# A change to a kernel

A Trainium2 kernel in raw Bass. Each change is traced through the code before it is run; then its result is given, and at the end why.

## The inputs

The reference program's inputs, by name, type and shape:

~~~text
x: float32 [3125, 128]
src: int32 [53125]
dst: int32 [53125]
L0_gnn_W: float32 [128, 128]
L0_gnn_b: float32 [128]
L0_gnn_gamma: float32 [128]
L0_gnn_beta: float32 [128]
L1_gnn_gcn_w: float32 [128, 128]
L1_gnn_gcn_b: float32 [128]
L1_gnn_gat_w: float32 [128, 256]
L1_gnn_att_src: float32 [2, 128]
L1_gnn_att_dst: float32 [2, 128]
L1_gnn_gat_b: float32 [128]
L1_gnn_ln_gamma: float32 [128]
L1_gnn_ln_beta: float32 [128]
L2_gnn_W: float32 [5, 256, 256]
L2_gnn_w_ih: float32 [768, 256]
L2_gnn_w_hh: float32 [768, 256]
L2_gnn_b_ih: float32 [768]
L2_gnn_b_hh: float32 [768]
L2_gnn_l0_w: float32 [256, 384]
L2_gnn_l0_b: float32 [256]
L2_gnn_l1_w: float32 [128, 256]
L2_gnn_l1_b: float32 [128]
L3_gnn_W_map: float32 [128, 128]
L3_gnn_b_map: float32 [128]
L3_gnn_W1: float32 [128, 64]
L3_gnn_att_src1: float32 [8, 8]
L3_gnn_att_dst1: float32 [8, 8]
L3_gnn_b1: float32 [64]
L3_gnn_W2: float32 [64, 128]
L3_gnn_att_src2: float32 [1, 128]
L3_gnn_att_dst2: float32 [1, 128]
L3_gnn_b2: float32 [128]
~~~

## The kernel

This version passes the check below. Parts that the changes do not touch are left out, as marked.

~~~python
from contextlib import ExitStack
import numpy as np
import concourse.bass as bass
from concourse import mybir
F32 = mybir.dt.float32
BF16 = mybir.dt.bfloat16
I32 = mybir.dt.int32
F16 = mybir.dt.float16
ALU = mybir.AluOpType
ACT = mybir.ActivationFunctionType
AX = mybir.AxisListType
P = 128
N = 3125
E = 53125
D = 128
NT = -(-N // P)
NP = NT * P
# ... lines 18 to 21 left out
ER = ET * P // EPR
ETR = EPR // P
REAL = ET + NT - 1
KJ = 8
KP = 59
STEPS = KP * KJ
HEADS = 8
ROWS = 64 + HEADS
SUMS = ROWS + HEADS + 1
EG = 11
BIG = 1e30
NEG = 0.2
EPS = 1e-5
S2 = 256
LAYERS = 5
W = 16
NW = 196
ND = NW * W
ROW = NT * W
# ... lines 41 to 43 left out
BK = 101
BJ = 4
BP = BK * BJ
HALF = BP // 2
# ... lines 48 to 54 stand in the diff
GT = 3
NGC = 8
assert REAL % EG == 0 and REAL % 4 == 0 and ER * EPR == ET * P and REAL - KP < STEPS - KP < REAL
assert ND >= N and BP > BSTEPS and NMC * MC == ND and 2 * HALF == BP
class Chain:
    def __init__(self, nc, name):
        self.nc, self.name = nc, name
        self.done = nc.alloc_semaphore(name + "_done")
        self.landed = nc.alloc_semaphore(name + "_landed")
        self.fetched = nc.alloc_semaphore(name + "_fetched")
# ... lines 65 to 68 left out
    def together(self):
        return _Together(self)
# ... lines 71 to 74 left out
    def op(self, engine, build):
        self._queue(engine, build, 0)
    def dma(self, engine, out, in_):
        self._queue(engine, lambda e: e.dma_start(out, in_), 1)
# ... lines 79 to 101 left out
            def _(e):
                emit(e, queues["p"])
            @block.tensor
            def _(e):
                emit(e, queues["t"])
            @block.vector
            def _(e):
                emit(e, queues["v"])
            @block.scalar
            def _(e):
                emit(e, queues["a"])
            @block.sync
            def _(e):
                emit(e, queues["s"])
                for c in chains:
                    wait(e, c, c.counts, (0, 0, 0))
# ... lines 118 to 126 left out
def half_way(lo, hi):
    return lo + 4 * ((hi - lo + 4) // 8)
# ... lines 129 to 132 left out
class EdgeTables:
    def __init__(self, k, st, ps):
        nc = k.nc
        self.k, self.ps = k, ps
        sb = lambda name, shape, dt=F32: k.sb("tables_" + name, shape, dt, st)
        self.si, self.di, self.pi, self.ni = (sb(w, [ER, EPR], I32) for w in ("src", "dst", "prev", "next"))
        self.pack = sb("pack", [ER, ETR, 4, P])
        self.first, self.first_f = sb("first", [ER, ETR], I32), sb("first_f", [ER, ETR])
# ... lines 141 to 145 left out
        self.tile_i = sb("tile_i", [KP, KJ], I32)
# ... lines 147 to 153 left out
        self.drawn, self.loaded, self.made, self.stored, self.counted, self.fetched, self.kept, self.turned, self.taken = (
            nc.alloc_semaphore("tables_" + n) for n in (
                "drawn", "loaded", "made", "stored", "counted", "fetched", "kept", "turned", "taken"))
    def gpsimd(self, e):
        small = dict(allow_small_or_imprecise_dtypes=True)
# ... lines 159 to 188 left out
        k, ps, made = self.k, self.ps, self.made
# ... lines 190 to 241 left out
        k, ps = self.k, self.ps
# ... lines 243 to 250 left out
        k, ps = self.k, self.ps
# ... lines 252 to 256 left out
        ps = self.ps
# ... lines 258 to 265 left out
    def tensor_turn(self, e):
        ps, ident = self.ps, self.k.ident
        e.wait_ge(self.made, 17)
        for n, t in enumerate((self.rows[:, :, 0:P], self.place_r, self.valid_r, self.last_r)):
            for j in range(KJ):
                mm = e.transpose(ps[:, n, KP * j:KP * (j + 1)], t[:, j, :], ident[0:KP, 0:KP])
            mm.then_inc(self.turned, 1)
# ... lines 273 to 275 left out
        mm.then_inc(self.turned, 1)
class Kernel:
    def __init__(self, nc, ins, out):
        self.nc, self.ins, self.out = nc, ins, out
        self.stack = ExitStack()
        self.count = 0
# ... lines 282 to 289 stand in the diff
        return stack.enter_context(self.nc.psum_tensor(self.name("psum"), list(shape), F32))
    def constants(self):
        sb = self.sb
        self.ident = sb("ident", [P, P])
        self.iota = sb("iota", [P, P])
# ... lines 295 to 309 stand in the diff
        self.edge_scratch = self.dram("edge_scratch", [ET, 4 * P])
        c = self.c = Chain(self.nc, "c")
        self.lanes = ((Chain(self.nc, "low"), 0, SPLIT), (Chain(self.nc, "high"), SPLIT, NT))
        with c.together():
            c.op("p", lambda e: e.memset(self.ident[:], 0.0))
            c.op("p", lambda e: e.iota(self.iota[:], [[1, P]], base=0, channel_multiplier=0,
                                       allow_small_or_imprecise_dtypes=True))
            c.op("p", lambda e: e.iota(self.pidx[:], [[1, 1]], base=0, channel_multiplier=1,
# ... lines 318 to 324 stand in the diff
                                                fill=1.0, base=0, pattern=[[-1, P]], channel_multiplier=1))
            c.op("v", lambda e: e.memset(self.live[0:LAST, :], 1.0))
# ... lines 327 to 332 stand in the diff
        st = ExitStack()
        keyt, lowt = self.sb("keyt", [P, 2, BP], F32, st), self.sb("lowt", [P, 2, BP], F32, st)
        keep_r, dest_r = self.sb("keep_r", [1, BP], I32, st), self.sb("dest_r", [1, BP], I32, st)
        seam_r = self.sb("seam_r", [1, 2], I32, st)
        node = self.sb("node", [P, NT], F32, st)
        tile_i, before = self.sb("node_tile", [P, NT], I32, st), self.sb("node_before", [P, NT], F32, st)
        scale, shift = self.sb("scale", [P, NT], F32, st), self.sb("shift", [P, NT], F32, st)
# ... lines 340 to 351 stand in the diff
        src, dst = self.ins["src"], self.ins["dst"]
        whole, rest = E // EPR, E % EPR
# ... lines 354 to 356 left out
        first, first_f = sb("first", [ER, 2], I32), sb("first_f", [ER, 2])
# ... lines 358 to 363 left out
        tile_i = sb("tile_i", [BK, BJ], I32)
# ... lines 365 to 369 left out
        (loaded, stored, fetched, counted, made, turned, taken) = (nc.alloc_semaphore("pairs_" + n) for n in (
            "loaded", "stored", "fetched", "counted", "made", "turned", "taken"))
        drawn = nc.alloc_semaphore("pairs_drawn")
        node, node_tile, before, dst_rows = nodes
        scale, shift = norm
# ... lines 375 to 380 left out
        numbered, spread, compared, tiled, normed, rooted, listed = (nc.alloc_semaphore("nodes_" + n) for n in (
            "numbered", "spread", "compared", "tiled", "normed", "rooted", "listed"))
        flat = ps[:].rearrange("p b n -> p (b n)")
        many = lambda ap: ap.rearrange("(a b) -> a b", b=EPR)
        one = lambda ap: ap.rearrange("(a b) -> a b", a=1)
        with nc.Block() as block:
            @block.gpsimd
            def _(e):
# ... lines 389 to 397 left out
                e.wait_ge(stored, 16)
# ... lines 399 to 403 left out
            def _(e):
                e.wait_ge(made, 1)
                e.dma_start(si[0:whole, :], many(src[0:whole * EPR])).then_inc(loaded, 16)
                e.dma_start(di[0:whole, :], many(dst[0:whole * EPR])).then_inc(loaded, 16)
                e.dma_start(si[whole:whole + 1, 0:rest], one(src[whole * EPR:E])).then_inc(loaded, 16)
                e.dma_start(di[whole:whole + 1, 0:rest], one(dst[whole * EPR:E])).then_inc(loaded, 16)
                e.wait_ge(made, 2)
# ... lines 411 to 416 stand in the diff
                e.memset(one_bf[:], 1.0)
                e.memset(si[:], 0)
                e.memset(di[:], NP).then_inc(made, 1)
                e.wait_ge(loaded, 64)
# ... lines 421 to 424 left out
                e.tensor_scalar(first[:], di[:, 0:EPR:SE], 4, None, ALU.arith_shift_right).then_inc(made, 1)
# ... lines 426 to 428 left out
                e.tensor_copy(first_f[:], first[:]).then_inc(made, 1)
# ... lines 430 to 507 left out
            def _(e):
                e.wait_ge(fetched, 16 * BJ)
                e.copy(src_i[:], rows[:, :, 0:SE]).then_inc(taken, 1)
                e.wait_ge(made, 18)
                e.copy(low_f[:], low_i[:]).then_inc(taken, 1)
                e.wait_ge(made, 19)
                e.copy(high_f[:], high_i[:]).then_inc(taken, 1)
                e.wait_ge(normed, 4)
                e.sqrt(scale[:], scale[:]).then_inc(rooted, 1)
                e.wait_ge(turned, 2)
                e.copy(lowt[:], ps[:, 4:6, 0:BP])
            @block.tensor
            def _(e):
# ... lines 521 to 538 left out
                mm.then_inc(turned, 1)
                e.wait_ge(taken, 2)
                for h in range(2):
                    for j in range(BJ):
                        mm = e.transpose(ps[:, 4 + h, BK * j:BK * (j + 1)], low_f[:, j, h * P:(h + 1) * P],
# ... lines 544 to 550 stand in the diff
        low = self.sb("count_low", [P, HRING, 2, P], F16, st)
        stage = self.sb("count_stage", [P, SRING, ROW], F16, st)
        seam = self.sb("count_seam", [P, 2, ROW], F16, st)
        pick = self.sb("count_pick", [P, 2 * P], F16, st)
        hots, made, evicted, again, mended = (nc.alloc_semaphore("counts_" + n) for n in (
            "hots", "made", "evicted", "again", "mended"))
        stored = [nc.alloc_semaphore(f"counts_stored{s}") for s in range(SRING)]
        adj = self.adj.rearrange("p w n -> p (w n)")
        order = [s * HALF + i for i in range(HALF) for s in range(2) if s * HALF + i < BSTEPS]
        top = (NW + SPARE - 1) * ROW
        node, node_tile, before, dst_rows = nodes
        scale, shift = norm
        near = self.sb("node_near", [P, NT, SE], F32, st)
        less = self.sb("node_less", [P, DG, SE], BF16, st)
        until, after = self.sb("node_until", [P, NT], F32, st), self.sb("node_after", [P, NT], F32, st)
        step_on = self.sb("node_step_on", [P, 2, P], F32, st)
# ... lines 567 to 572 stand in the diff
                for t in range(NT):
                    e.indirect_dma_start(out=near[:, t, :], out_offset=None, in_=dst_rows,
                                         in_offset=bass.IndirectOffsetOnAxis(ap=node_tile[:, t:t + 1], axis=0)
                                         ).then_inc(brought, 16)
            @block.vector
            def _(e):
                def degrees(at):
                    n, half = divmod(at, 2)
                    if n < parts and half == 0:
                        if n == 0:
                            e.wait_ge(brought, 16 * NT)
                        else:
                            e.wait_ge(summed, n)
# ... lines 586 to 620 left out
            def _(e):
                regs = [e.alloc_register(self.name("keep_reg")) for _ in range(4)]
                for j, k in enumerate(order):
# ... lines 624 to 628 left out
                    if j >= CRING:
                        e.wait_ge(evicted, j - CRING + 1)
                    if j == 110 + 8 * (2 * parts + 1):
# ... lines 632 to 637 stand in the diff
                        e.wait_ge(evicted, j - 1)
                        mm = e.matmul(ps[:, j % CRING, 0:ROW], pick[:, bass.ds(at[j % 4], P)], stage[:, (j - 2) % SRING, :],
# ... lines 640 to 642 left out
                own = e.snap(regs[0], min_val=0, max_val=P)
# ... lines 644 to 651 left out
            def _(e):
                for j in range(BSTEPS):
                    s = j % SRING
                    e.wait_ge(made, j + 1)
# ... lines 656 to 661 stand in the diff
                e.wait_ge(degree, 2)
                e.sqrt(self.dinv[:], self.dinv[:])
                e.wait_ge(made, BSTEPS + 1)
                e.copy(seam[:, 1, :], ps[:, 0, 0:ROW]).then_inc(evicted, 1)
            @block.sync
            def _(e):
                regs = [e.alloc_register(self.name("dest_reg")) for _ in range(4)]
                for j in range(BSTEPS):
                    s = j % SRING
                    if j % 4 == 0:
                        e.load(regs, dest_r[0:1, j:j + 4])
# ... lines 673 to 678 stand in the diff
                own = e.snap(regs[0], min_val=0, max_val=(NW - 1) * ROW)
                e.dma_start(seam[:, 0, :], adj[:, bass.ds(own, ROW)]).then_inc(again, 16)
                e.wait_ge(evicted, BSTEPS + 1)
                e.dma_start(adj[:, bass.ds(own, ROW)], seam[:, 1, :]).then_inc(mended, 16)
# ... lines 683 to 686 left out
    def dense_gcn(self, ps, own, out, bias):
        nc = self.nc
        st = ExitStack()
        parts = self.sb("gcn_parts", [P, NT, 3, D], BF16, st)
        cols = self.sb("gcn_adj", [P, 2, MC // W, ROW], F16, st)
        sums = self.sb("gcn_sums", [P, 2, MC], F32, st)
        grp = 5
        near, far, agg, summed, turned, added, ended = (nc.alloc_semaphore(self.name("gcn_" + n)) for n in (
            "near", "far", "agg", "summed", "turned", "added", "ended"))
        loaded = [nc.alloc_semaphore(self.name(f"gcn_loaded{s}")) for s in range(2)]
# ... lines 697 to 700 left out
            def _(e):
                for c, (lo, hi) in enumerate(spans):
                    if c >= 2:
                        e.wait_ge(agg, c - 1)
                    e.dma_start(cols[:, c % 2, 0:(hi - lo) // W, :], self.adj[:, lo // W:hi // W, :]).then_inc(loaded[c % 2], 16)
            @block.scalar
            def _(e):
                for n in range(NT // grp):
                    at = slice(n * grp, (n + 1) * grp)
                    e.copy(parts[:, at, 0, :], own[:, at, :]).then_inc(near, 1)
                for n in range(NT // grp):
                    at = slice(n * grp, (n + 1) * grp)
                    e.wait_ge(far, n + 1)
                    e.copy(parts[:, at, 1, :], own[:, at, :]).then_inc(near, 1)
                for c, (lo, hi) in enumerate(spans):
                    e.wait_ge(agg, c + 1)
                    if c >= 2:
                        e.wait_ge(turned, c - 1)
                    e.copy(sums[:, c % 2, 0:hi - lo], ps[:, c % 2, 0:hi - lo]).then_inc(summed, 1)
# ... lines 720 to 741 left out
                def turn(c):
                    e.wait_ge(summed, c + 1)
                    if c >= 2:
                        e.wait_ge(added, c - 1)
                    for q, (t, p) in enumerate(tiles[c]):
                        mm = e.transpose(ps[0:p, 2 + c % 2, q * P:(q + 1) * P], sums[:, c % 2, q * P:q * P + p], self.ident[:])
                    mm.then_inc(turned, 1)
# ... lines 749 to 765 left out
        (low, _, _), (high, _, _) = self.lanes
        low.run(high, *others)
    def to_features(self, ps, h, ht, width=D):
        flat = ps[:].rearrange("p b n -> p (b n)")
        for c, lo, hi in self.lanes:
            def turn(e, lo=lo, hi=hi):
                for t in range(lo, hi):
                    last = e.transpose(flat[0:width, t * P:(t + 1) * P], h[:, t, :], self.ident[:])
                return last
            c.op("t", turn)
            mid = half_way(lo, hi)
            with c.together():
                for engine, t0, t1 in (("v", lo, mid), ("a", mid, hi)):
                    at = slice(t0 * P, t1 * P)
                    c.op(engine, lambda e, engine=engine, at=at:
                         (e.copy if engine == "a" else e.tensor_copy)(ht[0:width, at], flat[0:width, at]))
    def layer_norm(self, st, x, d, gamma=None, beta=None):
        stats = self.sb("stats", [P, NT, 6], F32, st)
        both = self.sb("mean_var", [P, NT, 2], F32, st)
        scale, shift = self.sb("scale", [P, NT], F32, st), self.sb("shift", [P, NT], F32, st)
        for c, lo, hi in self.lanes:
# ... lines 787 to 814 left out
    def row(self, name, st, parts=P):
# ... lines 816 to 821 left out
    def columns(self, name, st):
        v = self.ins[name]
        t = self.sb(name, [P, v.shape[0] // P], F32, st)
        for j in range(v.shape[0] // P):
            self.c.dma("s", t[:, j:j + 1], v[j * P:(j + 1) * P].rearrange("(p a) -> p a", a=1))
        return t
    def matrix(self, name, st):
        v = self.ins[name]
        k, w = v.shape
        if k <= P:
            t = self.sb(name, [k, w], F32, st)
            self.c.dma("s", t[:], v)
        else:
            t = self.sb(name, [P, k // P, w], F32, st)
            for j in range(k // P):
                self.c.dma("s", t[:, j, :], v[j * P:(j + 1) * P, :])
        return t
    def gcn(self, h, weight, bias, out):
        c = self.c
        st = ExitStack()
        ps = self.psum(st)
# ... lines 843 to 846 left out
        own = self.sb("own", [P, NT, D], F32, st)
        ht = self.sb("ht", [P, NP], F32, inner)
        c.run()
        self.to_features(ps, h, ht)
        flat = ps[:].rearrange("p b n -> p (b n)")[:, 0:NP].rearrange("p (t w) -> p t w", w=D)
        for lane, lo, hi in self.lanes:
# ... lines 853 to 884 left out
        st = ExitStack()
        w, wa, _ = weights
# ... lines 887 to 894 left out
        ps = self.psum(st)
# ... lines 896 to 900 left out
        flat = ps[:].rearrange("p b n -> p (b n)")
# ... lines 902 to 923 left out
        for lane, lo, hi in self.lanes:
# ... lines 925 to 953 left out
        heads = hx[:, :, 0:64].rearrange("p t (h c) -> p t h c", h=HEADS)
        for lane, lo, hi in self.lanes:
# ... lines 956 to 962 left out
    def edge_chunks(self, ps, table, acc, high, tab, floor, minus, out_r, tab_r):
        nc = self.nc
        st = ExitStack()
# ... lines 966 to 968 left out
        place = self.sb("edge_place", [P, 2, EG * P], BF16, st)
# ... lines 970 to 987 left out
        flat = ps[:].rearrange("p b n -> p (b n)")
# ... lines 989 to 1000 left out
        with nc.Block() as block:
            @block.gpsimd
            def _(e):
                for c in range(KJ):
                    if c >= 2:
                        e.wait_ge(summed, c - 1)
                    for s in range(size[c]):
                        k = c * KP + s
                        e.indirect_dma_start(out=rows[:, c % 2, s, 0:ROWS], out_offset=None, in_=table,
                                             in_offset=bass.IndirectOffsetOnAxis(ap=self.src_idx[:, k:k + 1], axis=0)
                                             ).then_inc(fetched[c % 2], 16)
            @block.sync
            def _(e):
                for g in range(groups):
                    if g >= 2:
                        e.wait_ge(hots_t, g - 1)
                    of = self.row_scratch[g * EG * P:(g + 1) * EG * P]
                    e.dma_start(place[:, g % 2, :], of.partition_broadcast(P)).then_inc(placed[g % 2], 16)
# ... lines 1019 to 1154 left out
            def _(e):
# ... lines 1156 to 1159 left out
                for c in range(KJ):
# ... lines 1161 to 1205 left out
                                      stop=False, skip_group_check=True)
                    mm.then_inc(summed, 1)
# ... lines 1208 to 1214 stand in the diff
        kdim = w.shape[0]
        h1 = self.sb("gat_h", [P, NT, heads, D + 1], F32, st)
        y = ht[:].rearrange("p (t w) -> p t w", w=D)
        node_a = self.sb("gat_node_a", [P, NT, 2, heads], F32, st)
        q, as2, as8 = (self.sb("gat_" + n, [P, NT, heads], F32, st) for n in ("q", "as2", "as8"))
        wide_d = self.sb("gat_wide_d", [kdim, heads, P], F32, st)
        b4, shift = self.sb("gat_b4", [P, heads], F32, st), self.sb("gat_shift", [P, heads], F32, st)
        ident_h = self.sb("ident_h", [P, P], F16, st)
        ps = self.psum(st)
        inner = ExitStack()
        size = self.sb("gat_size", [P, heads, NT], F32, inner)
        most = self.sb("gat_most", [P, heads], F32, inner)
        spread = self.sb("gat_spread", [P, heads, P], F32, inner)
        flat = ps[:].rearrange("p b n -> p (b n)")
# ... lines 1229 to 1231 left out
        for lane, lo, hi in self.lanes:
# ... lines 1233 to 1272 left out
        with c.together():
            c.op("v", lambda e: e.tensor_scalar(shift[:], b4[:], -0.5 - 2.0 ** -20, None, ALU.mult))
            c.op("v", lambda e: e.reciprocal(most[:], b4[:]))
        c.op("v", lambda e: e.tensor_tensor(q[:], source, per_node(most), ALU.mult))
# ... lines 1277 to 1286 stand in the diff
        first = [sum(count[:u]) for u in range(len(count))]
        nu = len(count)
# ... lines 1289 to 1296 left out
        cols = self.sb("gat_adj", [P, ring, wide // W, ROW], F16, st)
# ... lines 1298 to 1308 left out
        names = ("most", "turned", "small", "spread", "rowed", "wide", "copied", "primed", "relus", "lowered", "exps", "weighed",
                 "summed", "inverse", "kept", "own", "set")
# ... lines 1311 to 1316 stand in the diff
        def ahead(g):
            return min(every, total + g + min(lead, 2 * (g + 1)))
# ... lines 1319 to 1329 left out
        with nc.Block() as block:
            @block.sync
            def _(e):
                for u, (lo, hi) in enumerate(span):
# ... lines 1334 to 1339 stand in the diff
                    e.wait_ge(loaded[u % ring], 16 * (u // ring) + 16)
                    for i, (t, p) in enumerate(tiles[u]):
                        at = cols[:, u % ring, 8 * i:8 * i + p // W, t * W:(t + 1) * W]
                        inst = e.tensor_tensor(at, at, ident_h[:, 0:p].rearrange("p (w n) -> p w n", n=W), ALU.add)
                    inst.then_inc(own, 1)
# ... lines 1345 to 1492 left out
            def _(e):
                def turn(u):
                    e.wait_ge(most, (u + 1) * ends)
                    if u:
                        e.wait_ge(rowed, u)
                    for h in range(heads):
                        for i, (t, p) in enumerate(tiles[u]):
                            mm = e.transpose(ps[0:p, 6 + h, i * P:(i + 1) * P], acc[:, u % 2, h, i * P:i * P + p], self.ident[:])
                    mm.then_inc(turned, 1)
# ... lines 1502 to 1530 left out
                for n in range(heads * nu):
# ... lines 1532 to 1535 left out
                    e.matmul(ps[:, n % 4, 0:up - lo], wide_d[:, h, :], ht[0:wide_d.shape[0], lo:up], start=True, stop=True).then_inc(widened, 1)
# ... lines 1537 to 1539 left out
                for g in range(every):
                    if g + 1 < every:
                        lower(g + 1)
                    if g == 0:
                        e.wait_ge(copied, heads * nu)
                    total_of(g)
                    if g in turn_at:
                        turn(turn_at[g])
# ... lines 1548 to 1554 stand in the diff
        st = ExitStack()
        ps = self.psum(st)
        sq = self.sb("sq", [P, NT, D], F32, st)
        mean, scale = self.sb("bn_mean", [P, D], F32, st), self.sb("bn_scale", [P, D], F32, st)
# ... lines 1559 to 1588 left out
    def gcn_gat_layer(self):
        c = self.c
        st = ExitStack()
# ... lines 1592 to 1597 stand in the diff
        self.layer_norm(inner, self.x[:], h[:])
        self.gcn(h, "L1_gnn_gcn_w", "L1_gnn_gcn_b", out[:])
        turn = ExitStack()
# ... lines 1601 to 1606 left out
        def finish(y):
# ... lines 1608 to 1613 left out
            for lane, lo, hi in self.lanes:
                at = slice(lo, hi)
# ... lines 1616 to 1622 stand in the diff
        st = ExitStack()
# ... lines 1624 to 1665 stand in the diff
            l0, l1 = self.matrix("L2_gnn_l0_w", mlp), self.matrix("L2_gnn_l1_w", mlp)
# ... lines 1667 to 1673 stand in the diff
        made, taken, turned = (nc.alloc_semaphore("mlp_" + n) for n in ("made", "taken", "turned"))
        stages = [(l0, m, (state[:, 0, :], state[:, 1, :], x1t[:]), y1[:, m, :], b0[:, m:m + 1]) for m in range(2)]
        stages.append((l1, 0, (y1[:, 0, :], y1[:, 1, :]), y2[:], b1[:, 0:1]))
        flat = ps[:].rearrange("p b n -> p (b n)")
        added = nc.alloc_semaphore("mlp_added")
        edges = EdgeTables(self, mlp, ps)
        with nc.Block() as block:
            @block.gpsimd
            def _(e):
                edges.gpsimd(e)
            @block.sync
            def _(e):
                edges.sync(e)
# ... lines 1687 to 1705 left out
            def _(e):
                for n, (w, m, sources, out, bias) in enumerate(stages):
                    for q in range(NMC):
                        e.wait_ge(made, n * NMC + q + 1)
                        e.activation(out[:, q * MC:(q + 1) * MC], ps[:, q, 0:MC], ACT.Relu, bias=bias).then_inc(taken, 1)
                edges.scalar_steps(e)
            @block.vector
            def _(e):
                edges.vector_rows(e)
                for t0, t1, p in ((0, 8, P), (8, 16, P), (16, NT - 1, P), (NT - 1, NT, ND - (NT - 1) * P)):
                    e.wait_ge(turned, t1)
                    inst = e.tensor_tensor(flat_x[0:p, t0 * P:t1 * P], flat_x[0:p, t0 * P:t1 * P], flat[0:p, t0 * P:t1 * P],
                                           ALU.add)
                inst.then_inc(added, 1)
# ... lines 1720 to 1779 stand in the diff
        agg, summed, made, reset, update, tanhs, steps, turned, part, spare, weights = (
            nc.alloc_semaphore("gates_" + w) for w in (
                "agg", "summed", "made", "reset", "update", "tanh", "steps", "turned", "part", "left", "weights"))
        loaded = [nc.alloc_semaphore(f"gates_loaded{b}") for b in range(2)]
        last = LAYERS * NGC
# ... lines 1785 to 1792 left out
        def whole(own):
            full = [t for t, p in own if p == P]
            runs = [(full[0], len(full), P)] if full else []
            return runs + [(t, 1, p) for t, p in own if p < P]
# ... lines 1797 to 1811 stand in the diff
                    two = tiles(i)
                    for b, own in enumerate((two[0:2], two[2:])):
                        e.wait_ge(steps, 10 * i + 10)
                        if i:
                            e.wait_ge(spare, 4 * (i - 1) + b + 1)
                        for q, (t, p) in enumerate(own):
                            for f in range(2):
                                mm = e.transpose(ps[0:p, 6 + b, (2 * q + f) * P:(2 * q + f + 1) * P],
                                                 state[:, f, t * P:t * P + p], self.ident[:])
                        mm.then_inc(turned, 1)
# ... lines 1822 to 1829 stand in the diff
                        count = 2 * i + f
# ... lines 1831 to 1856 left out
                for i in range(last):
# ... lines 1858 to 1864 stand in the diff
                    for t in range(NT):
# ... lines 1866 to 1985 left out
        st = ExitStack()
# ... lines 1987 to 1989 left out
        ht = self.sb("ht3", [P, NP], F32, st)
# ... lines 1991 to 1994 left out
        first = self.sb("first3", [P, NP], F32, inner)
# ... lines 1996 to 1999 left out
        ps = self.psum(inner)
        self.to_features(ps, h, first)
        flat = ps[:].rearrange("p b n -> p (b n)")
        for lane, lo, hi in self.lanes:
# ... lines 2004 to 2028 left out
        turn = ExitStack()
# ... lines 2030 to 2061 left out
    arrays, ins = {}, {}
# ... lines 2063 to 2066 left out
        ins[name] = nc.dram_tensor(name, a.shape, mybir.dt.from_np(a.dtype), kind="ExternalInput").ap()
# ... lines 2068 to 2071 left out
~~~

## The check

Each version is built for the chip and then run in the instruction-level simulator with its race detector on. The run must end, and the outputs must be finite and agree with the reference within bounds. A version can fail by a data race, a semaphore race, a deadlock, NaN or inf, wrong values, a read of memory that it has not written, or a refusal by the build. The simulator fills memory that was never written with NaN and refuses most reads of bytes that still belong to an earlier tile.

## Change 1, to the kernel above

~~~diff
--- before.py
+++ after.py
@@ -48,7 +48,7 @@
 SPARE = 8
 HRING = 4
 SRING = 8
-CRING = 7
+CRING = 6
 DG = 5
 MC = 448
 NMC = ND // MC
@@ -282,8 +282,10 @@
     def name(self, what):
         self.count += 1
         return f"{what}_{self.count}"
-    def sb(self, what, shape, dt=F32, stack=None):
-        return (stack or self.stack).enter_context(self.nc.sbuf_tensor(self.name(what), shape, dt))
+    def sb(self, what, shape, dt=F32, stack=None, side=None):
+        return (stack or self.stack).enter_context(self.nc.sbuf_tensor(self.name(what), shape, dt, side=side))
+    def far(self, what, shape, dt=F32, stack=None):
+        return self.sb(what, shape, dt, stack, "right")
     def dram(self, what, shape, dt=F32):
         return self.nc.dram_tensor(self.name(what), shape, dt, kind="Internal").ap()
     def psum(self, stack, shape=(P, 8, 512)):
@@ -295,15 +297,6 @@
         self.pidx = sb("pidx", [P, 1])
         self.ones = sb("ones", [P, P])
         self.live = sb("live", [P, P])
-        self.src_idx = sb("src_idx", [P, STEPS], I32)
-        self.place = sb("place", [P, STEPS])
-        self.window = sb("window", [1, STEPS + 4], I32)
-        self.valid = sb("valid", [P, STEPS])
-        self.last = sb("last", [P, STEPS])
-        self.cut_start = sb("cut_start", [KP, KJ, P])
-        self.cut_last = sb("cut_last", [KP, KJ, P])
-        self.rows_start = sb("rows_start", [8, STEPS])
-        self.rows_last = sb("rows_last", [8, STEPS])
         self.dinv = sb("dinv", [P, NT])
         self.x = sb("x", [P, NT, D])
         self.row_scratch = self.dram("row_scratch", [STEPS * P], BF16)
@@ -318,7 +311,6 @@
                                        allow_small_or_imprecise_dtypes=True))
             c.op("v", lambda e: e.memset(self.ones[:], 1.0))
             c.op("v", lambda e: e.memset(self.live[:], 0.0))
-            c.op("v", lambda e: e.memset(self.window[:], 0))
             c.op("v", lambda e: e.memset(self.x[:, NT - 1, :], 0.0))
         with c.together():
             c.op("p", lambda e: e.affine_select(out=self.ident[:], in_=self.ident[:], compare_op=ALU.not_equal,
@@ -327,6 +319,16 @@
             x = self.ins["x"]
             c.dma("s", self.x[:, 0:NT - 1, :], node_rows(x[0:(NT - 1) * P, :]))
             c.dma("s", self.x[0:LAST, NT - 1, :], x[(NT - 1) * P:N, :])
+    def edge_places(self):
+        self.src_idx = self.far("src_idx", [P, STEPS], I32)
+        self.place = self.far("place", [P, STEPS])
+        self.window = self.far("window", [1, STEPS + 4], I32)
+        self.valid = self.far("valid", [P, STEPS])
+        self.last = self.far("last", [P, STEPS])
+        self.cut_start = self.far("cut_start", [KP, KJ, P])
+        self.cut_last = self.far("cut_last", [KP, KJ, P])
+        self.rows_start = self.far("rows_start", [8, STEPS])
+        self.rows_last = self.far("rows_last", [8, STEPS])
     def adjacency(self, h):
         nc = self.nc
         self.adj = self.dram("adj", [P, NW + SPARE, ROW], F16)
@@ -340,12 +342,18 @@
         dst_rows = self.dram("dst_rows", [NS, SE])
         iota_hot, iota_low = self.sb("iota_hot", [P, ROW], F16, st), self.sb("iota_low", [P, P], F16, st)
         ps = self.psum(st)
+        self.folded_rows = self.dram("folded_rows", [LAYERS, P, 2 * 3 * S2])
+        wih = self.sb("wih", [P, 2, 3 * S2], F32, st)
+        wl = self.sb("wl", [P, LAYERS, 2, S2], F32, st)
+        folded = self.sb("folded", [P, 2, 2, 3 * S2], F32, st)
+        fold_loaded = nc.alloc_semaphore("fold_loaded")
+        fold = wih, wl, folded, fold_loaded
         self.adjacency_tables(ps, keyt, lowt, keep_r, dest_r, seam_r, iota_hot, iota_low,
-                              (node, tile_i, before, dst_rows), (scale, shift))
+                              (node, tile_i, before, dst_rows), (scale, shift), fold)
         self.adjacency_counts(ps, keyt, lowt, keep_r, dest_r, seam_r, iota_hot, iota_low,
-                              (node, tile_i, before, dst_rows), (scale, shift), h)
+                              (node, tile_i, before, dst_rows), (scale, shift), fold, h)
         st.close()
-    def adjacency_tables(self, ps, keyt, lowt, keep_r, dest_r, seam_r, iota_hot, iota_low, nodes, norm):
+    def adjacency_tables(self, ps, keyt, lowt, keep_r, dest_r, seam_r, iota_hot, iota_low, nodes, norm, fold):
         nc = self.nc
         st = ExitStack()
         sb = lambda *a: self.sb(*a, stack=st)
@@ -411,6 +419,11 @@
                 e.dma_start(table.rearrange("(p g) w -> p (g w)", g=2),
                             pack[:].rearrange("p g c q -> p (g c q)")).then_inc(stored, 16)
                 e.dma_start(dst_rows.rearrange("(p g) w -> p g w", g=2), pack[:, :, 1, :]).then_inc(spread, 16)
+                wih, wl, folded, fold_loaded = fold
+                for j in range(2):
+                    e.dma_start(wih[:, j, :], self.ins["L2_gnn_w_ih"][j * P:(j + 1) * P, :]).then_inc(fold_loaded, 16)
+                for l in range(LAYERS):
+                    e.dma_start(wl[:, l, :, :], self.ins["L2_gnn_W"][l].rearrange("(j p) w -> p j w", p=P)).then_inc(fold_loaded, 16)
                 e.wait_ge(spread, 16)
             @block.vector
             def _(e):
@@ -544,7 +557,7 @@
                                          self.ident[0:BK, 0:BK])
                 mm.then_inc(turned, 1)
         st.close()
-    def adjacency_counts(self, ps, keyt, lowt, keep_r, dest_r, seam_r, iota_hot, iota_low, nodes, norm, h):
+    def adjacency_counts(self, ps, keyt, lowt, keep_r, dest_r, seam_r, iota_hot, iota_low, nodes, norm, fold, h):
         nc = self.nc
         st = ExitStack()
         hot = self.sb("count_hot", [P, HRING, 2, ROW], F16, st)
@@ -567,6 +580,10 @@
         brought, under, summed, ended, moved, degree = (nc.alloc_semaphore("degree_" + n) for n in (
             "brought", "under", "summed", "ended", "moved", "degree"))
         parts = NT // DG
+        wih, wl, folded, fold_loaded = fold
+        folds, kept = nc.alloc_semaphore("fold_made"), nc.alloc_semaphore("fold_kept")
+        laid = [nc.alloc_semaphore(f"fold_laid{b}") for b in range(2)]
+        fold_at = {104 + 12 * n: n for n in range(4 * LAYERS)}
         with nc.Block() as block:
             @block.gpsimd
             def _(e):
@@ -632,6 +649,17 @@
                         e.wait_ge(ended, 2)
                         e.matmul(ps[:, 7, 0:NT], step_on[:, 0, :], until[:], start=True, stop=False)
                         e.matmul(ps[:, 7, 0:NT], step_on[:, 1, :], after[:], start=False, stop=True).then_inc(moved, 1)
+                    if j in fold_at:
+                        n = fold_at[j]
+                        l, m, half = n // 4, n // 2 % 2, n % 2
+                        if n == 0:
+                            e.wait_ge(fold_loaded, 16 * (LAYERS + 2))
+                        else:
+                            e.wait_ge(kept, n)
+                        for i in range(2):
+                            mm = e.matmul(ps[:, 6, 0:384], wl[:, l, i, m * P:(m + 1) * P], wih[:, i, half * 384:(half + 1) * 384],
+                                          start=i == 0, stop=i == 1)
+                        mm.then_inc(folds, 1)
                     for g in range(2):
                         mm = e.matmul(ps[:, j % CRING, 0:ROW], low[:, b, g, :], hot[:, b, g, :], start=g == 0, stop=j < 2 and g == 1)
                     if j >= 2:
@@ -656,6 +684,13 @@
                     if j >= SRING:
                         e.wait_ge(stored[s], 16 * (j // SRING))
                     e.copy(stage[:, s, :], ps[:, j % CRING, 0:ROW]).then_inc(evicted, 1)
+                    if j - 4 in fold_at:
+                        n = fold_at[j - 4]
+                        l, m, half = n // 4, n // 2 % 2, n % 2
+                        e.wait_ge(folds, n + 1)
+                        if l >= 2:
+                            e.wait_ge(laid[l % 2], 16 * (l // 2))
+                        e.copy(folded[:, l % 2, m, half * 384:(half + 1) * 384], ps[:, 6, 0:384]).then_inc(kept, 1)
                     if j >= 8 and j % 4 == 0 and j // 4 - 2 < NT:
                         t = j // 4 - 2
                         e.activation(h[:, t, :], self.x[:, t, :], ACT.Relu, scale=scale[:, t:t + 1], bias=shift[:, t:t + 1])
@@ -673,6 +708,12 @@
                         at = [e.snap(r, min_val=0, max_val=top) for r in regs]
                     e.wait_ge(evicted, j + 1)
                     e.dma_start(adj[:, bass.ds(at[j % 4], ROW)], stage[:, s, :]).then_inc(stored[s], 16)
+                    if j - 6 in fold_at and fold_at[j - 6] % 4 == 3:
+                        l = fold_at[j - 6] // 4
+                        e.wait_ge(kept, 4 * l + 4)
+                        e.dma_start(self.folded_rows[l], folded[:, l % 2, :, :].rearrange("p m w -> p (m w)")).then_inc(laid[l % 2], 16)
+                for b in range(2):
+                    e.wait_ge(laid[b], 16 * len(range(b, LAYERS, 2)))
                 for s in range(SRING):
                     e.wait_ge(stored[s], 16 * len(range(s, BSTEPS, SRING)))
                 e.load(regs[:1], seam_r[0:1, 1:2])
@@ -1208,7 +1249,7 @@
                 for r in out_regs + tab_regs:
                     e.free_register(r)
         st.close()
-    def dense_attend(self, ht, weights, heads, finish):
+    def dense_attend(self, ht, weights, heads, finish, load=None):
         c = self.c
         st = ExitStack()
         w, wa, _ = weights
@@ -1277,10 +1318,10 @@
         c.op("v", lambda e: e.tensor_scalar(q[:], q[:], 0.5, None, ALU.add))
         c.run()
         inner.close()
-        self.dense_weights(ps, h1, y, node_a, q, as2, as8, b4, shift, ident_h, wide_d, ht, heads)
+        self.dense_weights(ps, h1, y, node_a, q, as2, as8, b4, shift, ident_h, wide_d, ht, heads, load)
         finish(y)
         st.close()
-    def dense_weights(self, ps, h1, y, node_a, q, as2, as8, b4, shift, ident_h, wide_d, ht, heads):
+    def dense_weights(self, ps, h1, y, node_a, q, as2, as8, b4, shift, ident_h, wide_d, ht, heads, load):
         nc = self.nc
         st = ExitStack()
         count = [3, 3, 3, 4, 4, 4, 4]
@@ -1311,6 +1352,7 @@
         most, turned, small, spread, rowed, widened, copied, primed, relus, lowered, exps, weighed, summed, inverse, kept, own, ready = (
             nc.alloc_semaphore(self.name("gat_" + n)) for n in names)
         loaded = [nc.alloc_semaphore(self.name(f"gat_loaded{b}")) for b in range(ring)]
+        also = nc.alloc_semaphore(self.name("gat_also")) if load else None
         dst = node_a[:, :, 1, :].rearrange("p t h -> p h t")
         width = lambda u: span[u][1] - span[u][0]
         items = 10
@@ -1334,6 +1376,8 @@
                     if u >= ring:
                         e.wait_ge(weighed, (u - ring + 1) * total)
                     e.dma_start(cols[:, u % ring, 0:(hi - lo) // W, :], self.adj[:, lo // W:hi // W, :]).then_inc(loaded[u % ring], 16)
+                if load:
+                    load(e, also)
             @block.vector
             def _(e):
                 def add_own(u):
@@ -1548,7 +1592,7 @@
                     if g in rows_at:
                         rows(rows_at[g])
         if heads == 2:
-            nc.clear_and_free_semaphores([most, turned, small, spread, rowed, widened, copied, primed, relus, lowered, exps, weighed, summed, inverse, kept, own, ready] + loaded)
+            nc.clear_and_free_semaphores([most, turned, small, spread, rowed, widened, copied, primed, relus, lowered, exps, weighed, summed, inverse, kept, own, ready] + loaded + [also])
         st.close()
     def add_batch_norm_relu(self, x1, h, gamma, beta):
         c = self.c
@@ -1592,6 +1636,9 @@
         with c.together():
             g, b, bias = (self.row("L1_gnn_" + n, st) for n in ("ln_gamma", "ln_beta", "gat_b"))
         ht = self.sb("ht1", [P, NP], F32, st)
+        self.gated_stack = ExitStack()
+        self.whh = self.far("whh", [P, 2, 3 * S2], F32, self.gated_stack)
+        self.bih, self.bhh = (self.far(n, [P, 6], F32, self.gated_stack) for n in ("bih", "bhh"))
         weights = self.attention_weights(st, "L1_gnn_gat_w", "L1_gnn_att_src", "L1_gnn_att_dst", 2, D)
         inner = ExitStack()
         h, out = self.sb("h1", [P, NT, D], F32, inner), self.sb("out1", [P, NT, D], F32, inner)
@@ -1616,7 +1663,14 @@
                 lane.op("v", lambda e, at=at: e.tensor_tensor(self.x[:, at, :], self.x[:, at, :], y[:, at, :], ALU.add))
             self.run_lanes()
             last.close()
-        self.dense_attend(ht, weights, 2, finish)
+        def load(e, done):
+            for j in range(2):
+                e.dma_start(self.whh[:, j, :], self.ins["L2_gnn_w_hh"][j * P:(j + 1) * P, :]).then_inc(done, 16)
+            for t, name in ((self.bih, "L2_gnn_b_ih"), (self.bhh, "L2_gnn_b_hh")):
+                for j in range(6):
+                    e.dma_start(t[:, j:j + 1], self.ins[name][j * P:(j + 1) * P].rearrange("(p a) -> p a", a=1)).then_inc(done, 16)
+            e.wait_ge(done, 14 * 16)
+        self.dense_attend(ht, weights, 2, finish, load)
         st.close()
     def gated_layer(self):
         nc, c = self.nc, self.c
@@ -1624,42 +1678,50 @@
         state = self.sb("state", [P, 2, ND], F32, st)
         flat_x = self.x[:].rearrange("p t w -> p (t w)")
         away = self.dram("away", [2, P, NP])
-        folded_rows = self.dram("folded_rows", [LAYERS, P, 2 * 3 * S2])
         loop = ExitStack()
-        with c.together():
-            whh = self.matrix("L2_gnn_w_hh", loop)
-            bih, bhh = self.columns("L2_gnn_b_ih", loop), self.columns("L2_gnn_b_hh", loop)
         brz = self.sb("brz", [P, 6], F32, loop)
         parts = [self.sb(f"parts{b}", [P, NT, 3, 2, P], BF16, loop) for b in range(2)]
+        cols = self.sb("gate_adj", [P, 2, MC // W, ROW], F16, loop)
+        folded = self.sb("folded", [P, 2, 3 * S2], F32, loop)
+        work = self.sb("gate_work", [P, 8 * MC], F32, loop)
+        h = work[:, 0:NP].rearrange("p (t w) -> p t w", w=D)
         ps = self.psum(loop)
+        flat = ps[:].rearrange("p b n -> p (b n)")
+        first = ExitStack()
         with c.together():
-            c.op("v", lambda e: e.tensor_tensor(brz[:], bih[:], bhh[:], ALU.add))
+            c.op("v", lambda e: e.tensor_tensor(brz[:], self.bih[:], self.bhh[:], ALU.add))
+            c.dma("s", folded[:].rearrange("p m w -> p (m w)"), self.folded_rows[0])
+            for n in range(2):
+                c.dma("s", cols[:, n, 0:GT * P // W, :], self.adj[:, n * GT * P // W:(n + 1) * GT * P // W, :])
             c.dma("s", away[0, :, :], flat_x)
             for b in range(2):
                 c.op("p", lambda e, b=b: e.memset(parts[b][:, NT - 1, :, :, :], 0.0))
             c.op("p", lambda e: e.memset(state[:, 1, :], 0.0))
-        c.run()
-        self.fold(ps, folded_rows)
-        first = ExitStack()
-        h = self.sb("h2", [P, NT, D], F32, first)
-        x1t = self.sb("x1t", [P, NP], F32, first)
-        self.layer_norm(first, self.x[:], h[:])
-        self.to_features(ps, h, x1t)
+        self.layer_norm(first, self.x[:], h)
         for lane, lo, hi in self.lanes:
-            at, cols = slice(lo, hi), slice(lo * P, hi * P)
-            live = slice(lo * P, min(hi * P, ND))
+            at, live = slice(lo, hi), slice(lo * P, min(hi * P, ND))
+            def turn(e, lo=lo, hi=hi):
+                for t in range(lo, hi):
+                    last = e.transpose(flat[:, t * P:(t + 1) * P], h[:, t, :], self.ident[:])
+                return last
+            lane.op("t", turn)
+            mid = half_way(lo, hi) * P
             with lane.together():
-                lane.op("v", lambda e, live=live: e.tensor_copy(state[:, 0, live], x1t[:, live]))
-                lane.dma("s", away[1, :, cols], x1t[:, cols])
+                lane.op("v", lambda e, live=live, mid=mid: e.tensor_copy(state[:, 0, live.start:mid], flat[:, live.start:mid]))
                 lane.op("a", lambda e, at=at: e.copy(parts[0][:, at, 0, 0, :], h[:, at, :]))
-            lane.op("v", lambda e, at=at: e.tensor_tensor(h[:, at, :], h[:, at, :], parts[0][:, at, 0, 0, :], ALU.subtract))
+                lane.op("a", lambda e, live=live, mid=mid: e.copy(state[:, 0, mid:live.stop], flat[:, mid:live.stop]))
+            with lane.together():
+                lane.dma("s", away[1, :, live], state[:, 0, live])
+                lane.op("v", lambda e, at=at: e.tensor_tensor(h[:, at, :], h[:, at, :], parts[0][:, at, 0, 0, :], ALU.subtract))
             lane.op("a", lambda e, at=at: e.copy(parts[0][:, at, 1, 0, :], h[:, at, :]))
             lane.op("v", lambda e, at=at: e.tensor_tensor(parts[0][:, at, 2, 0, :], h[:, at, :], parts[0][:, at, 1, 0, :],
                                                           ALU.subtract))
         self.run_lanes(c)
         first.close()
-        self.gated_steps(ps, state, parts, whh, brz, bih, bhh, folded_rows)
+        self.gated_steps(ps, state, parts, brz, cols, folded, work)
         loop.close()
+        self.gated_stack.close()
+        self.edge_places()
         mlp = ExitStack()
         ps = self.psum(mlp)
         with c.together():
@@ -1667,7 +1729,8 @@
             b0, b1 = self.columns("L2_gnn_l0_b", mlp), self.columns("L2_gnn_l1_b", mlp)
             x1t = self.sb("x1t", [P, NP], F32, mlp)
             c.dma("s", flat_x, away[0, :, :])
-            c.dma("a", x1t[:], away[1, :, :])
+            c.dma("a", x1t[:, 0:ND], away[1, :, 0:ND])
+            c.op("v", lambda e: e.memset(self.window[:], 0))
         c.run()
         y1 = self.sb("y1", [P, 2, ND], F32, mlp)
         y2 = self.sb("y2", [P, ND], F32, mlp)
@@ -1720,60 +1783,14 @@
                 edges.vector_steps(e)
         mlp.close()
         st.close()
-    def fold(self, ps, folded_rows):
-        nc = self.nc
-        st = ExitStack()
-        wih = self.sb("wih", [P, 2, 3 * S2], F32, st)
-        wl = self.sb("wl", [P, 2, 2, S2], F32, st)
-        folded = self.sb("folded", [P, 2, 2, 3 * S2], F32, st)
-        loaded, made, kept = (nc.alloc_semaphore("fold_" + n) for n in ("loaded", "made", "kept"))
-        stored = [nc.alloc_semaphore(f"fold_stored{b}") for b in range(2)]
-        with nc.Block() as block:
-            @block.sync
-            def _(e):
-                for j in range(2):
-                    e.dma_start(wih[:, j, :], self.ins["L2_gnn_w_ih"][j * P:(j + 1) * P, :]).then_inc(loaded, 16)
-                for l in range(LAYERS):
-                    if l >= 2:
-                        e.wait_ge(made, l - 1)
-                    for j in range(2):
-                        e.dma_start(wl[:, l % 2, j, :], self.ins["L2_gnn_W"][l, j * P:(j + 1) * P, :]).then_inc(loaded, 16)
-                    e.wait_ge(loaded, 32 * (l + 2))
-            @block.tensor
-            def _(e):
-                for l in range(LAYERS):
-                    e.wait_ge(loaded, 32 * (l + 2))
-                    if l >= 2:
-                        e.wait_ge(kept, l - 1)
-                    for m in range(2):
-                        for half in range(2):
-                            for j in range(2):
-                                mm = e.matmul(ps[:, 4 * (l % 2) + 2 * m + half, 0:384], wl[:, l % 2, j, m * P:(m + 1) * P],
-                                              wih[:, j, half * 384:(half + 1) * 384], start=j == 0, stop=j == 1)
-                    mm.then_inc(made, 1)
-            @block.scalar
-            def _(e):
-                for l in range(LAYERS):
-                    b = l % 2
-                    e.wait_ge(made, l + 1)
-                    if l >= 2:
-                        e.wait_ge(stored[b], 16 * (l // 2))
-                    e.copy(folded[:, b, :, :].rearrange("p m (f w) -> p (m f) w", f=2),
-                           ps[:, 4 * b:4 * b + 4, 0:384]).then_inc(kept, 1)
-                    e.wait_ge(kept, l + 1)
-                    e.dma_start(folded_rows[l], folded[:, b, :, :].rearrange("p m w -> p (m w)")).then_inc(stored[b], 16)
-                for b in range(2):
-                    e.wait_ge(stored[b], 16 * len(range(b, LAYERS, 2)))
-        st.close()
-    def gated_steps(self, ps, state, parts, whh, brz, bih, bhh, folded_rows):
+    def gated_steps(self, ps, state, parts, brz, cols, folded, work):
         nc = self.nc
         st = ExitStack()
         most = max(min(GT * P * (c + 1), ND) - GT * P * c if c < NGC - 1 else ND - GT * P * c for c in range(NGC))
-        cols = self.sb("gate_adj", [P, 2, most // W, ROW], F16, st)
-        folded = self.sb("folded", [P, 2, 3 * S2], F32, st)
-        rz = self.sb("rz", [P, 2, 2, most], F32, st)
-        n = self.sb("n", [P, 2, most], F32, st)
-        d = self.sb("d", [P, 2, most], F32, st)
+        whh, bih, bhh = self.whh, self.bih, self.bhh
+        rz = work[:, 0:4 * most].rearrange("p (f g n) -> p f g n", f=2, g=2)
+        n = work[:, 4 * most:6 * most].rearrange("p (f n) -> p f n", f=2)
+        d = work[:, 6 * most:8 * most].rearrange("p (f n) -> p f n", f=2)
         flat_x = self.x[:].rearrange("p t w -> p (t w)")
         sums = flat_x[:, 0:4 * most].rearrange("p (b f n) -> p b f n", b=2, f=2)
         left = flat_x[:, 4 * most:4 * most + 1024].rearrange("p (b n) -> p b n", b=2)
@@ -1797,15 +1814,13 @@
         with nc.Block() as block:
             @block.sync
             def _(e):
-                for i in range(last):
+                for i in range(2, last):
                     lo, hi = span(i)
+                    e.wait_ge(agg, i - 1)
+                    e.dma_start(cols[:, i % 2, 0:(hi - lo) // W, :], self.adj[:, lo // W:hi // W, :]).then_inc(loaded[i % 2], 16)
                     if i % NGC == 0:
-                        if i:
-                            e.wait_ge(made, 8 * i)
-                        e.dma_start(folded[:].rearrange("p m w -> p (m w)"), folded_rows[i // NGC]).then_inc(weights, 16)
-                    if i >= 2:
-                        e.wait_ge(agg, i - 1)
-                    e.dma_start(cols[:, i % 2, 0:(hi - lo) // W, :], self.adj[:, lo // W:hi // W, :]).then_inc(loaded[i % 2], 16)
+                        e.wait_ge(made, 8 * i)
+                        e.dma_start(folded[:].rearrange("p m w -> p (m w)"), self.folded_rows[i // NGC]).then_inc(weights, 16)
             @block.tensor
             def _(e):
                 def turn(i):
@@ -1822,8 +1837,8 @@
                 def gates(i):
                     lo, hi = span(i)
                     w = hi - lo
-                    if i % NGC == 0:
-                        e.wait_ge(weights, 16 * (i // NGC) + 16)
+                    if i and i % NGC == 0:
+                        e.wait_ge(weights, 16 * (i // NGC))
                     e.wait_ge(summed, i + 1)
                     for f in range(2):
                         r, hn, z = (slice(g * S2 + f * P, g * S2 + (f + 1) * P) for g in (0, 2, 1))
@@ -1858,7 +1873,8 @@
                     lo, hi = span(i)
                     layer, c = divmod(i, NGC)
                     now = parts[layer % 2]
-                    e.wait_ge(loaded[i % 2], 16 * (i // 2) + 16)
+                    if i >= 2:
+                        e.wait_ge(loaded[i % 2], 16 * (i // 2))
                     e.wait_ge(summed, i)
                     if layer and c == 0:
                         e.wait_ge(spare, 4 * (i - 3) + 4)
~~~

### Trace

1. Hunks in order.
 - `CRING` goes from 7 to 6, so the count ring uses PSUM banks 0 to 5.
 - `sb` gains `side`; `far` allocates on the right. Nine edge tables move from `constants` to `edge_places`. The `window` memset moves to the MLP phase.
 - `adjacency` gains `wih`, `wl`, `folded` and `fold_loaded`. Seven loads go on sync. PE folds into bank 6, scalar copies it out, sync stores it.
 - `dense_attend` gains `load`, 14 DMAs on `also`; `whh`, `bih`, `bhh` become right-side tensors.
 - `gated_layer`: `cols`, `folded` and `work` are allocated early; `h` lies in `work`. The `c.run()` and `fold` are removed, and `first` chunks are preloaded. `state` is filled from PSUM.
 - `x1t` is reloaded over `0:ND` only.
 - `gated_steps`: loads begin at i=2; the wait values shift.

2. Fold loads. `fold_loaded` gets 2 + 5 = 7 DMAs, 112. PE waits `16 * (LAYERS + 2)` = 112 at n=0, the full total, as the Trainium skill's DMA page demands. The shapes `[P,2,256]` and `(j p) w -> p j w` agree. Closed.

3. Can the fold stall? n=0: PE at j=104, scalar at j=108, after its own copy of step 108. n=1: PE at j=116 waits `kept` ≥ 1, set by scalar at 108, which needs PE only up to 108. Last, n=19: PE at 332, scalar at 336, sync at 338. 53125 edges in steps of 256 make 208, plus NW-1 = 195, giving about 403 steps, in keeping with `BP > BSTEPS` and BP = 404. All trips occur. Sync stores l=0 at j=146 after `kept` ≥ 4, which scalar reached at j=144. No cycle.

4. `folded` slots: l=2 (n=8, scalar at j=204) waits `laid[0]` ≥ 16 from l=0's store; l=4 waits 32. The final waits are 48 for b=0 and 32 for b=1, matching three and two stores. Only one store per semaphore is in flight. Bank 6 is rewritten only after `kept` ≥ n, and N=384 fp32 fits one bank. Degree work shows bank 7. Closed.

5. `CRING` = 6: is the ring wait still right? `e.wait_ge(evicted, j - CRING + 1)`: at j=6 it needs one eviction, that of j=0 in bank 0. The scalar copy uses the same `j % CRING`. If BSTEPS is 403, step 402 now also lies in bank 0, the seam's bank. The seam matmul is left out; its input `seam[:, 0, :]` comes from a DMA issued after all `stored` waits, and those follow all evictions. Nothing shown contradicts order.

6. Attention load: 2 + 6 + 6 = 14 DMAs, and `e.wait_ge(done, 14 * 16)` precedes the block's end. `also` is cleared after the block with the others. `+ [also]` would hold None only for a two-head call with no load; the printed call passes one. The right-side stack frees `whh` in `gated_stack.close()` before `edge_places()`. `window` is zeroed by vector before the `c.run()` that precedes `EdgeTables`. Closed.

7. Space. The constants lose about 21 KB. The adjacency gains 6144 + 10240 + 12288 = 28672 bytes, about 7 KB net. `work` replaces `rz`, `n`, `d` byte for byte: 8*448*4 = 14336. No squeeze is visible.

8. `gated_steps` counts. i=0 and 1 use preloaded `cols`. i=2 waits `loaded[0]` ≥ 16, the first in-loop load; i=3 the same on `loaded[1]`; i=39 waits 16*19 = 304, and odd i from 3 to 39 make 19 loads. `weights`: i=8 waits 16. Sync issues `cols` for i=8 first, then waits `made` ≥ 64, all gates of the first eight chunks; those need no later load. Closed.

9. New transpose path. `h` needs 3200 of `work`'s 3584 columns. In each lane the transposes precede a `together` in which vector reads PSUM up to `mid` and scalar the rest. `half_way` moves from `lo` in groups of four tiles, 512 columns, so a bank-aligned lane start yields a bank-aligned `mid`; SPLIT is left out, but the same split served `to_features`. `h` is overwritten by subtract only after that `together`. Closed. `x1t` columns past ND are unwritten, but the printed MLP stages read NMC*MC = ND columns.

10. What stands between chain `c` and the lanes now? Formerly `c.run()` finished the memsets, then `fold` ran, then the lanes were queued. Now `c` still holds
 `c.op("p", lambda e, b=b: e.memset(parts[b][:, NT - 1, :, :, :], 0.0))`
 and is run by `self.run_lanes(c)`, that is `low.run(high, *others)`: three chains in one block. Each `Chain` has its own `done`, `landed` and `fetched`, and the closing lines wait per chain.

11. Do they touch the same bytes? Memset b=0 covers `parts[0]` tile 24, all three parts, both f, all 128 columns, on GpSimd. The high lane has `hi` = NT = 25 and runs `e.copy(parts[0][:, at, 0, 0, :], h[:, at, :])` on scalar, then parts 1 (scalar) and 2 (vector). `at` includes 24, so f=0 of tile 24 is written by both. `state[:, 1, :]` against `state[:, 0, ...]` is disjoint, `parts[1]` is untouched by lanes, and `away[0]` reads `x` beside lane reads only.

12. Does anything order the two writes? The lane's scalar copy follows the lane's own transposes. None of the printed lane operations runs on GpSimd or waits on `c`. Elsewhere, `gcn`, whose lanes need results from `c`, calls `c.run()` first, before `to_features`. The Trainium overview states that engines are independent and meet only through semaphores. Left out are the body of `layer_norm` and the chain's queue merging; a GpSimd operation inside the high lane could add order by accident, and nothing printed shows one. If the memset landed last it would also zero tile 24's features, but the unordered pair itself is what a race detector meets.

13. Weighing: the fold, ring, preload and stack changes all close. The removed `c.run()` leaves a GpSimd memset and scalar/vector writes to `parts[0][:, 24, :, 0, :]` without a common semaphore. The forecast is a data race in the gated layer's preparation, tempered by the unseen lane operations.

Verdict before the run: it fails with a data race (chance of passing: 33 in 100).

### Result

The version failed with a data race.

~~~text
RaceCondition: Single-core race (core 0)
WRITE(parts0_201) without proper synchronization with prior op WRITE(parts0_201) which is Pool instruction #47, but this WRITE is only synchronized with Pool instructions through #46.
Prior Instruction I-20432 :  PL Memset wait:S[c_landed]>=224 out=[dt.bfloat16@parts0_201_set+18432:[[19200, 128], [1, 768]]] mode=Const constant=0  update:S[c_done]++1
Current Instruction I-20592 : ACT TensorCopy wait:S[high_done]>=206 out=[dt.bfloat16@parts0_201_set+9216:[[19200, 128], [768, 13], [1, 128]]] in=[dt.float32@gate_work_205_set+1536:[[3584, 128], [1, 1664]]]  update:S[high_done]++1
~~~

## Trying a fix

Steps 11 and 12 name the pair: Pool #47 clears 768 elements of `parts[0]` from 18432, tile 24; the high lane's ACT copy starts at 9216 and spans 13 tiles to it, waiting only on `high_done`. The memset must precede the copy in that lane.

~~~diff
--- before.py
+++ after.py
@@ -1695,7 +1695,7 @@
                 c.dma("s", cols[:, n, 0:GT * P // W, :], self.adj[:, n * GT * P // W:(n + 1) * GT * P // W, :])
             c.dma("s", away[0, :, :], flat_x)
-            for b in range(2):
-                c.op("p", lambda e, b=b: e.memset(parts[b][:, NT - 1, :, :, :], 0.0))
+            c.op("p", lambda e: e.memset(parts[1][:, NT - 1, :, :, :], 0.0))
             c.op("p", lambda e: e.memset(state[:, 1, :], 0.0))
+        self.lanes[1][0].op("p", lambda e: e.memset(parts[0][:, NT - 1, :, :, :], 0.0))
         self.layer_norm(first, self.x[:], h)
         for lane, lo, hi in self.lanes:
~~~

The memset of `parts[0]` becomes an earlier step of the high lane, whose chain orders it before all three writes of tile 24; `parts[1]` and `state[:, 1, :]` stay in `c` and meet no lane write. No space or hand-written count changes. The risks are the left-out queue merging with a GpSimd step in a lane, and a later fault in the shifted gate waits or the right-side tables that this race hid. A pass is likely. Chance of passing: 80 in 100.

The patched version passed the check.

The pass confirms that the memset of `parts[0]`, queued on the high lane, is ordered before that lane's writes of tile 24; the patched version was not run on a chip. The patch cures the fault. It gives up the overlap of this one memset with the high lane's layer norm and keeps the rest of the change. Restoring `c.run()` before `self.layer_norm(first, self.x[:], h)` should order the pair too, but that was not run.

## Why change 1 failed

The deciding rule is the overview page's in the Trainium skill: engines run in parallel and meet only through semaphores. Before the change, `c.run()` and `self.fold(ps, folded_rows)` stood between the memsets and the lanes. A chip has the same hazard: a late memset would zero tile 24's features (not run; how often the memset would be late is not known).

The trace in hindsight. The forecast was right. Steps 10 to 12 decided it, and they hold: the removed `c.run()`, the shared tile 24, and no printed lane operation on GpSimd or waiting on `c`.

Step 12 left open whether the unprinted `layer_norm` body adds order by accident; the message settles that it does not, with Pool covered only through #46. Step 9 rested on an unseen SPLIT; the printed offset 9216 = 12 × 768 gives 12, and 12 × 128 = 1536 is a multiple of 512, so the high lane starts on a bank. Step 3's 403 steps, used again in step 5, rest on unprinted definitions. The patched version leaves the fold, ring and preload alone and passes, in keeping with steps 2 to 8.

To carry over. To carry over: when a change drops a `run()` that stood between one chain's operations and those of other chains, list each buffer the first chain writes or reads, down to the tile, and find what orders each overlapping pair in which at least one side writes, and in PSUM each pair of different engines on one bank and quadrant, reads included.
